# A change to a kernel

A Trainium2 kernel in Tile. Each change is traced through the code before it is run; then its result is given, and at the end why.

## The inputs

The reference program's inputs, by name, type and shape:

~~~text
x: float32 [16, 64, 256]
ctx_1024: float32 [16, 1601, 256]
L0_xattn_Wq: float32 [256, 256]
L0_xattn_bq: float32 [256]
L0_xattn_Wk: float32 [256, 256]
L0_xattn_bk: float32 [256]
L0_xattn_Wv: float32 [256, 256]
L0_xattn_bv: float32 [256]
L0_xattn_Wo: float32 [256, 256]
L0_xattn_bo: float32 [256]
L0_attn_weight_q: float32 [256, 256]
L0_attn_weight_k: float32 [256, 256]
L0_attn_weight_v: float32 [256, 256]
L0_attn_theta: float32 [256]
L0_ffn_in_proj_w: float32 [768, 256]
L0_ffn_in_proj_b: float32 [768]
L0_ffn_out_proj_w: float32 [256, 256]
L0_ffn_out_proj_b: float32 [256]
L0_ffn_ln1_g: float32 [256]
L0_ffn_ln1_b: float32 [256]
L0_ffn_ln2_g: float32 [256]
L0_ffn_ln2_b: float32 [256]
L0_ffn_wg: float32 [256, 8]
L0_ffn_w1: float32 [8, 256, 1024]
L0_ffn_b1: float32 [8, 1024]
L0_ffn_w2: float32 [8, 1024, 256]
L0_ffn_b2: float32 [8, 256]
L1_xattn_norm_w: float32 [256]
L1_xattn_norm_b: float32 [256]
L1_xattn_norm1_w: float32 [256]
L1_xattn_norm1_b: float32 [256]
L1_xattn_Wq: float32 [256, 256]
L1_xattn_bq: float32 [256]
L1_xattn_Wk: float32 [256, 256]
L1_xattn_bk: float32 [256]
L1_xattn_Wv: float32 [256, 256]
L1_xattn_bv: float32 [256]
L1_xattn_Wo: float32 [256, 256]
L1_xattn_bo: float32 [256]
L1_attn_input_weights: float32 [256, 256]
L1_attn_xis: float32 [256]
L1_attn_proj_matrix: float32 [256, 256]
L1_ffn_q_node_w: float32 [15, 256]
L1_ffn_q_node_b: float32 [15]
L1_ffn_q_w1: float32 [16, 256, 64]
L1_ffn_q_b1: float32 [16, 64]
L1_ffn_q_w2: float32 [16, 64, 256]
L1_ffn_q_b2: float32 [16, 256]
L1_ffn_k_node_w: float32 [15, 256]
L1_ffn_k_node_b: float32 [15]
L1_ffn_k_w1: float32 [16, 256, 64]
L1_ffn_k_b1: float32 [16, 64]
L1_ffn_k_w2: float32 [16, 64, 256]
L1_ffn_k_b2: float32 [16, 256]
L1_ffn_v_node_w: float32 [15, 256]
L1_ffn_v_node_b: float32 [15]
L1_ffn_v_w1: float32 [16, 256, 64]
L1_ffn_v_b1: float32 [16, 64]
L1_ffn_v_w2: float32 [16, 64, 256]
L1_ffn_v_b2: float32 [16, 256]
~~~

## The kernel

This version passes the check below. Parts that the changes do not touch are left out, as marked.

~~~python
import math
from contextlib import ExitStack
import concourse.bass as bass
import concourse.tile as tile
from concourse import mybir
from concourse._compat import with_exitstack
from concourse.masks import make_identity
F32 = mybir.dt.float32
I32 = mybir.dt.int32
AF = mybir.ActivationFunctionType
ALU = mybir.AluOpType
AX = mybir.AxisListType
PSUM = bass.MemoryType.PSUM
P = 128
D = 256
B = 16
NQ = 64
NT = B * NQ
NB = NT // P
S = 1601
NC = 13
TAIL = S - 12 * P
SCH = [(0, 512), (512, 512), (1024, 512), (1536, S - 1536)]
PARTS = [(0, 4, 4 * P), (4, 3, 3 * P), (7, 3, 3 * P), (10, 3, S - 10 * P)]
NPART = len(PARTS)
KEY_STEPS = ((1, 0), (3, 0), (3, 1), (1, 1), (2, 0), (2, 1), (0, 0), (0, 1))
TURN_STEPS = ((3, 0), (3, 1), (1, 0), (1, 1), (2, 0), (2, 1), (0, 0), (0, 1))
VALUE_STEPS = (2, 1, 1, 2, 2, 2, 2, 1)
NEG = -3.0e38
MASKED = -1.0e30
EPS = 1e-5
GAMMA = 0.96875
TOP_K = 32
NE = 8
CAP = NT // NE
FF = 1024
COLS = {}
# ... lines 38 to 47 left out
NCOLS = _at
ROWS = ("L0_xattn_bo", "mha_bv", "mha_bo", "ln1_g", "ln1_b", "ln2_g", "ln2_b",
        "L1_bq", "L1_bv", "L1_bo", "xis")
NODES = 15
NROWS = len(ROWS) * D + 3 * NODES
# ... lines 53 to 74 left out
):
    nc = tc.nc
    const = ctx.enter_context(tc.tile_pool(name="const", bufs=1))
    small = ctx.enter_context(tc.tile_pool(name="small", bufs=3))
    def load_square(pool, src, n, name):
        t = pool.tile([P, n, 2, D], F32, name=name, tag=name)
        nc.gpsimd.dma_start(
            out=t.rearrange("p n c o -> p (n c) o"),
            in_=src.rearrange("(m p) o -> p m o", p=P),
        )
        return t
    X = const.tile([P, NB, D], F32, name="X")
    for k0 in (0, 4):
# ... lines 88 to 91 left out
    cols = const.tile([P, NCOLS], F32, name="cols")
    rows = const.tile([P, NROWS], F32, name="rows")
    def col(name, i):
        at, n = COLS[name]
        assert i < n
        return cols[:, at + i : at + i + 1]
    def row(name):
        at = ROWS.index(name) * D
        return rows[:, at : at + D]
    ident = const.tile([P, P], F32, name="ident")
    make_identity(nc, ident)
    ones = const.tile([P, P], F32, name="ones")
    nc.gpsimd.memset(ones, 1.0)
    eps = const.tile([P, 1], F32, name="eps")
    nc.gpsimd.memset(eps, EPS)
    eps2 = const.tile([P, 1], F32, name="eps2")
    nc.gpsimd.memset(eps2, EPS * EPS)
    nc.scalar.activation(small.tile([P, 1], F32, name="root"), eps, AF.Sqrt)
    turn = [0]
    def evacuate(dst, src):
        turn[0] += 1
        if turn[0] % 2:
            nc.scalar.copy(dst, src)
        else:
            nc.vector.tensor_copy(dst, src)
    def moments(src, k0, n, scale=1.0, bias=eps):
        st = small.tile([P, NB, 6], F32, name="ln_st", tag="ln_st")
        mv = small.tile([P, NB, 2], F32, name="ln_mv", tag="ln_mv")
        for k in range(n):
            nc.vector.bn_stats(out=st[:, k, :], in_=src[:, k0 + k, :])
            nc.vector.bn_aggr(out=mv[:, k, :], in_=st[:, k, :])
        rstd = small.tile([P, NB], F32, name="ln_rstd", tag="ln_rstd")
        nc.scalar.activation(rstd[:, 0:n], mv[:, 0:n, 1], AF.Sqrt, bias=bias, scale=scale)
        nc.vector.reciprocal(rstd[:, 0:n], rstd[:, 0:n])
        return mv, rstd
    HALVES = ((0, 4), (4, 4))
    def layernorm(dst, src, scale=1.0, bias=eps, halves=HALVES):
        for k0, n in halves:
            mv, rstd = moments(src, k0, n, scale, bias)
            for k in range(n):
                nc.vector.tensor_scalar(
                    dst[:, k0 + k, :], src[:, k0 + k, :], mv[:, k, 0:1], rstd[:, k : k + 1],
                    ALU.subtract, ALU.mult,
                )
    def transposed(src, pool, write, halves=(0, 1)):
        for half in halves:
            for c in range(2):
                ps = pool.tile([P, 512], F32, name="ps_t", tag="mm")
                for j in range(4):
                    nc.tensor.transpose(
                        ps[:, j * P : (j + 1) * P],
                        src[:, half * 4 + j, c * P : (c + 1) * P],
                        ident,
                    )
                write(c, half, ps)
    def to_cols(dst):
        def write(c, half, ps):
            evacuate(dst[:, c, half * 512 : (half + 1) * 512], ps)
        return write
    def project_T(pool, w, src, write, halves=(0, 1)):
        for half in halves:
            for oc in range(2):
                ps = pool.tile([P, 512], F32, name="ps_p", tag="mm")
                for dc in range(2):
                    nc.tensor.matmul(
                        ps,
                        lhsT=w[:, dc, oc * P : (oc + 1) * P],
                        rhs=src[:, dc, half * 512 : (half + 1) * 512],
                        start=(dc == 0),
                        stop=(dc == 1),
                    )
                write(oc, half, ps)
    def project(pool, w, src, write):
        for k in range(NB):
            ps = pool.tile([P, D], F32, name="ps_n", tag="mm")
            for dc in range(2):
                nc.tensor.matmul(
                    ps,
                    lhsT=src[:, dc, k * P : (k + 1) * P],
                    rhs=w[:, dc, :],
                    start=(dc == 0),
                    stop=(dc == 1),
                )
            write(k, ps)
    def biased(dst, name):
        def write(oc, half, ps):
            nc.scalar.activation(
                dst[:, oc, half * 512 : (half + 1) * 512], ps, AF.Identity, bias=col(name, oc)
            )
        return write
    def load_mem(pool, b):
        t = pool.tile([P, NC, D], F32, name="memt", tag="memt")
        nc.sync.dma_start(
            out=t[:, 0:12, :], in_=mem[b, 0 : 12 * P, :].rearrange("(c p) d -> p c d", p=P)
        )
        nc.sync.dma_start(out=t[0:TAIL, 12, :], in_=mem[b, 12 * P : S, :])
        return t
    def chunk(c):
        return P if c < 12 else TAIL
    with ExitStack() as ph:
        wp = ph.enter_context(tc.tile_pool(name="x0_w", bufs=1))
        act = ph.enter_context(tc.tile_pool(name="x0_act", bufs=1))
        memp = ph.enter_context(tc.tile_pool(name="x0_mem", bufs=6))
        work = ph.enter_context(tc.tile_pool(name="x0_work", bufs=2))
        ps_s = ph.enter_context(tc.tile_pool(name="x0_ps_s", bufs=1, space=PSUM))
        ps_m = ph.enter_context(tc.tile_pool(name="x0_ps_m", bufs=3, space=PSUM))
        ps_u = ph.enter_context(tc.tile_pool(name="x0_ps_u", bufs=1, space=PSUM))
# ... lines 199 to 201 left out
        def turned_pair(k, mems, memTs):
            for h in range(2):
                mems.append(load_mem(memp, 2 * k + h))
                memTs.append(work.tile([P, 2, S], F32, name="mT", tag="mT"))
            for n0, n in SCH:
                for h in range(2):
                    for dc in range(2):
                        pt = ps_m.tile([P, 512], F32, name="pt", tag="mm")
# ... lines 210 to 218 left out
        xnT = act.tile([P, 2, NT], F32, name="xnT", tag="b")
        qT = act.tile([P, 2, NT], F32, name="qT", tag="c")
        qbk = act.tile([P, NB], F32, name="qbk", tag="qbk")
        qkTs = []
        latest = [None]
        def queries(half):
            xn = act.tile([P, NB // 2, D], F32, name="xn", tag=f"a{half}")
# ... lines 226 to 232 left out
            for c in range(2):
                pt = ps_m.tile([P, 512], F32, name="ps_t", tag="mm")
# ... lines 235 to 240 left out
            qkT = act.tile([P, 2, NT // 2], F32, name="qkT", tag=f"a{half}")
            qkTs.append(qkT)
            project_T(ps_m, wk, qT, lambda oc, _, ps: evacuate(qkT[:, oc, :], ps), (half,))
            ps = ps_m.tile([P, NB // 2], F32, name="ps_b", tag="mm")
# ... lines 245 to 257 left out
        for _ in turned_pair(0, first_mems, first_memTs):
            pass
        nc.sync.dma_start(out=rows, in_=rows_in.partition_broadcast(P))
        UT = act.tile([P, 2, NT], F32, name="UT", tag="b")
        def scored_pair(k, memTs, sco):
            sc = ps_s.tile([P, 2048], F32, name="sc", tag="sc")
# ... lines 264 to 279 left out
        def choose(sco):
            left = work.tile([P, S], F32, name="left", tag="left", bufs=1)
            pr = work.tile([P, S], F32, name="pr", tag="pr")
            top = small.tile([P, TOP_K], F32, name="top", tag="top")
            nmax = small.tile([P, 1], F32, name="nmax", tag="nmax")
# ... lines 285 to 292 left out
            e32 = small.tile([P, TOP_K], F32, name="e32", tag="e32")
            tot = small.tile([P, 1], F32, name="tot", tag="tot")
            nc.scalar.activation(e32, top, AF.Exp, bias=nmax, accum_out=tot)
            rtot = small.tile([P, 1], F32, name="rtot", tag="rtot")
# ... lines 297 to 301 left out
        def gather(k, mems, pr, rtot):
            aT = work.tile([P, NC, P], F32, name="aT", tag="aT", bufs=1)
            for c0 in range(0, NC, 4):
                pt = ps_m.tile([P, 512], F32, name="pt", tag="mm")
# ... lines 306 to 318 left out
            pu = ps_u.tile([P, D], F32, name="pu", tag="pu")
# ... lines 320 to 330 left out
            un = work.tile([P, D], F32, name="un", tag="un")
            nc.vector.tensor_scalar(un, pu, rtot, None, ALU.mult)
            pt = ps_m.tile([P, D], F32, name="pt2", tag="mm")
# ... lines 334 to 342 left out
        for k in range(NB + 2):
            last = gather(k - 2, *chosen.pop(k - 2)) if k >= 2 else iter(())
            if k < NB:
# ... lines 346 to 350 left out
                sco = work.tile([P, S], F32, name="sco", tag="sco", bufs=1)
# ... lines 352 to 361 left out
        cT = act.tile([P, 2, NT], F32, name="cT", tag="c")
        project_T(ps_m, wvT, UT, biased(cT, "L0_xattn_bv"))
        def add0(k, ps):
            nc.vector.tensor_tensor(X[:, k, :], X[:, k, :], row("L0_xattn_bo"), ALU.add)
            nc.vector.tensor_tensor(X[:, k, :], X[:, k, :], ps, ALU.add)
# ... lines 367 to 369 left out
    wp = x1.enter_context(tc.tile_pool(name="x1_w", bufs=1))
    memp = x1.enter_context(tc.tile_pool(name="x1_mem", bufs=2))
    kvp = x1.enter_context(tc.tile_pool(name="x1_kv", bufs=2))
    early = ExitStack()
    ps_early = early.enter_context(tc.tile_pool(name="x1_ps_e", bufs=2, space=PSUM))
    w_x = load_square(wp, w_x1, 4, "w_x")
    wq, wk, wv, wo = (w_x[:, i, :, :] for i in range(4))
    def normalise(mt):
        st = small.tile([P, NC, 6], F32, name="m_st", tag="m_st")
        mv = small.tile([P, NC, 2], F32, name="m_mv", tag="m_mv")
        nc.gpsimd.memset(mv[:, 12, :], 1.0)
        for c in range(NC):
            m = chunk(c)
            nc.vector.bn_stats(out=st[0:m, c, :], in_=mt[0:m, c, :])
            nc.vector.bn_aggr(out=mv[0:m, c, :], in_=st[0:m, c, :])
            yield
        sd = small.tile([P, NC], F32, name="m_sd", tag="m_sd")
        nc.scalar.activation(sd, mv[:, :, 1], AF.Sqrt, bias=eps)
        rstd = small.tile([P, NC], F32, name="m_rstd", tag="m_rstd")
        nc.vector.reciprocal(rstd, sd)
        nmean = small.tile([P, NC], F32, name="m_nmean", tag="m_nmean")
        nc.gpsimd.tensor_scalar(nmean, mv[:, :, 0], -1.0, None, ALU.mult)
        for c in range(NC):
            m = chunk(c)
            nc.gpsimd.tensor_scalar(
                mt[0:m, c, :], mt[0:m, c, :], nmean[0:m, c : c + 1], rstd[0:m, c : c + 1],
                ALU.add, ALU.mult,
            )
            yield
    def turned_mem(mt, mT, pool):
        for part, dc in TURN_STEPS:
            c0, nch, n = PARTS[part]
            pt = pool.tile([P, 512], F32, name="pt", tag="mm")
# ... lines 403 to 414 left out
    def new_mT():
        return kvp.tile([P, 2, S], F32, name="mT", tag="mT")
    def keys(mT, kT, pool):
        for part, oc in KEY_STEPS:
            c0, _, n = PARTS[part]
            n0 = c0 * P
            ps = pool.tile([P, 512], F32, name="ps_k", tag="mm")
# ... lines 422 to 434 left out
    def values(mT, v, pool, copy):
        c0 = 0
        for n in VALUE_STEPS:
            m = chunk(c0)
            ps = pool.tile([P, 2, D], F32, name="ps_v", tag="mm")
# ... lines 440 to 453 left out
    def new_kv(b):
        pool = kvs_of[b % 2]
        return (
            pool.tile([P, 2, S], F32, name="kT", tag="kT"),
            pool.tile([P, NC, D], F32, name="v", tag="v"),
        )
    mems, mTs, kvs, kvs_of = {}, {}, {}, {}
    def fetch(b):
        mems[b] = load_mem(memp, b)
        return normalise(mems[b])
    def run(steps):
        for _ in steps:
            pass
    kvs_of[0] = x1.enter_context(tc.tile_pool(name="x1_kv0", bufs=1))
    with ExitStack() as ph:
        wp = ph.enter_context(tc.tile_pool(name="rt_w", bufs=1))
        act = ph.enter_context(tc.tile_pool(name="rt_act", bufs=1))
        ps_m = ph.enter_context(tc.tile_pool(name="rt_ps", bufs=6, space=PSUM))
        w = load_square(wp, w_ret, 3, "w_ret")
        diff = act.tile([P, P], F32, name="diff")
# ... lines 474 to 477 left out
        decay = act.tile([P, P], F32, name="decay")
        nc.scalar.activation(decay, diff, AF.Exp, scale=math.log(GAMMA))
# ... lines 480 to 484 left out
        pos = act.tile([P, NQ], F32, name="pos")
# ... lines 486 to 489 left out
        thetas = act.tile([P, 2, NQ], F32, name="thetas")
# ... lines 491 to 495 left out
        xn = act.tile([P, NB, D], F32, name="xn")
        layernorm(xn, X)
        xnT = act.tile([P, 2, NT], F32, name="xnT")
        transposed(xn, ps_m, to_cols(xnT))
        def turned(dst):
            def write(oc, half, ps):
                nc.vector.tensor_tensor(
                    dst[:, oc, half * 512 : (half + 1) * 512].rearrange("p (b t) -> p b t", t=NQ),
                    ps.rearrange("p (b t) -> p b t", t=NQ),
                    thetas[:, oc, :].unsqueeze(1).to_broadcast([P, 8, NQ]),
                    ALU.mult,
                )
            return write
        qT = act.tile([P, 2, NT], F32, name="qT")
        kT = act.tile([P, 2, NT], F32, name="kT")
        v = act.tile([P, NB, D], F32, name="v")
# ... lines 512 to 514 left out
        sT = act.tile([P, NB, P], F32, name="sT")
        for g in range(2):
            ps = ps_m.tile([P, 4, P], F32, name="ps_r", tag="mm")
# ... lines 518 to 531 left out
        for k in range(NB):
            ps = ps_m.tile([P, D], F32, name="ps_o", tag="mm")
            nc.tensor.matmul(ps, lhsT=sT[:, k, :], rhs=v[:, k, :], start=True, stop=True)
            nc.vector.tensor_tensor(X[:, k, :], X[:, k, :], ps, ALU.add)
    with ExitStack() as ph:
        wp = ph.enter_context(tc.tile_pool(name="ff_w", bufs=1))
        keep = ph.enter_context(tc.tile_pool(name="ff_keep", bufs=1))
        dram = ph.enter_context(
            tc.tile_pool(name="ff_dram", bufs=1, space=bass.MemoryType.DRAM)
        )
        ps_m = ph.enter_context(tc.tile_pool(name="ff_ps", bufs=2, space=PSUM))
        w = load_square(wp, w_mha, 4, "w_mha")
        wg = wp.tile([P, 2, NE], F32, name="wg")
        nc.gpsimd.dma_start(out=wg, in_=w_gate.rearrange("(c p) e -> p c e", p=P))
        disp = dram.tile([2 * NT, D], F32, name="disp")
        done = dram.tile([NT, D], F32, name="done")
        zero = wp.tile([P, D], F32, name="zero")
        nc.gpsimd.memset(zero, 0.0)
        nc.sync.dma_start(
            out=disp[0:NT, :].rearrange("(e p) d -> p e d", p=P),
            in_=zero.unsqueeze(1).to_broadcast([P, NE, D]),
        )
        xa = keep.tile([P, NB, D], F32, name="xa")
        layernorm(xa, X)
        y1 = keep.tile([P, NB, D], F32, name="y1")
        with ExitStack() as sub:
            act = sub.enter_context(tc.tile_pool(name="mha_act", bufs=1))
            work = sub.enter_context(tc.tile_pool(name="mha_work", bufs=2))
            ps_e = sub.enter_context(tc.tile_pool(name="mha_ps_e", bufs=2, space=PSUM))
            ps_o = sub.enter_context(tc.tile_pool(name="mha_ps_o", bufs=2, space=PSUM))
            same = act.tile([P, 8, 16], F32, name="same")
# ... lines 563 to 572 left out
            xaT = act.tile([P, 2, NT], F32, name="xaT")
            def by_position(c, half, ps):
                evacuate(
                    xaT[:, c, :].rearrange("p (n l) -> p l n", l=B)[:, half * 8 : (half + 1) * 8, :],
                    ps.rearrange("p (l n) -> p l n", n=NQ),
                )
            transposed(xa, ps_m, by_position)
            qT = act.tile([P, 2, NT], F32, name="qT")
            kT = act.tile([P, 2, NT], F32, name="kT")
            v = act.tile([P, NB, D], F32, name="v")
# ... lines 583 to 588 left out
            oT = act.tile([P, 2, NT], F32, name="oT")
            for gg in range(NB // 2):
                aTs = []
                for par, pool in ((0, ps_e), (1, ps_o)):
                    ps = pool.tile([P, 4, P], F32, name="ps_h", tag="sc")
# ... lines 594 to 603 left out
                    sm = work.tile([P, 4, P], F32, name="sm", tag=f"sm{par}")
                    nc.vector.scalar_tensor_tensor(sm, ps, 0.125, same4, ALU.mult, ALU.add)
                    mx = small.tile([P, 4], F32, name="mx", tag="mx")
# ... lines 607 to 611 left out
                    su = small.tile([P, 4], F32, name="su", tag="su")
                    nc.vector.reduce_sum(out=su, in_=sm, axis=AX.X)
                    rs = small.tile([P, 4], F32, name="rs", tag="rs")
# ... lines 615 to 618 left out
                    pt = ps_m.tile([P, 4, P], F32, name="pt", tag="mm")
                    for i in range(4):
                        nc.tensor.transpose(pt[:, i, :], sm[:, i, :], ident)
                    aT = work.tile([P, 4, P], F32, name="aT", tag=f"aT{par}")
                    evacuate(aT, pt)
                    aTs.append(aT)
                po = ps_m.tile([P, 2, 2, P], F32, name="po", tag="mm")
# ... lines 626 to 641 left out
            def add_mha(k, ps):
                nc.vector.tensor_tensor(xa[:, k, :], xa[:, k, :], row("mha_bo"), ALU.add)
                nc.vector.tensor_tensor(xa[:, k, :], xa[:, k, :], ps, ALU.add)
            project(ps_m, w[:, 3, :, :], oT, add_mha)
        def scaled(dst, src, g, then):
            for k0, n in HALVES:
                mv, rstd = moments(src, k0, n)
                for k in range(n):
                    nc.vector.scalar_tensor_tensor(
                        dst[:, k0 + k, :], src[:, k0 + k, :], mv[:, k, 0:1], row(g),
                        ALU.subtract, ALU.mult,
                    )
                    then(k0 + k, rstd[:, k : k + 1])
        def shifted(k, rstd):
            nc.vector.scalar_tensor_tensor(
                y1[:, k, :], y1[:, k, :], rstd, row("ln1_b"), ALU.mult, ALU.add
            )
        scaled(y1, xa, "ln1_g", shifted)
# ... lines 660 to 662 left out
        with ExitStack() as sub:
            act = sub.enter_context(tc.tile_pool(name="moe_act", bufs=1))
            work = sub.enter_context(tc.tile_pool(name="moe_work", bufs=2))
            ew = sub.enter_context(tc.tile_pool(name="moe_ew", bufs=2))
            ps_x = sub.enter_context(tc.tile_pool(name="moe_ps", bufs=4, space=PSUM))
            def load_expert(e):
                w1 = ew.tile([P, 2, FF], F32, name="w1", tag="w1")
                nc.sync.dma_start(out=w1, in_=moe_w1[e].rearrange("(c p) f -> p c f", p=P))
                w2 = ew.tile([P, 8, D], F32, name="w2", tag="w2")
                nc.sync.dma_start(out=w2, in_=moe_w2[e].rearrange("(c p) d -> p c d", p=P))
                b2 = ew.tile([1, D], F32, name="b2", tag="b2")
                nc.sync.dma_start(out=b2, in_=moe_b2[e : e + 1, :])
                return w1, w2, b2
            experts = {e: load_expert(e) for e in range(2)}
            spare = act.tile([P, NB], F32, name="spare")
# ... lines 678 to 681 left out
            rank = act.tile([P, NE], F32, name="rank")
# ... lines 683 to 686 left out
            before = act.tile([P, P], F32, name="before")
# ... lines 688 to 692 left out
            y1T = act.tile([P, 2, NT], F32, name="y1T", tag="y1T")
            transposed(y1, ps_x, to_cols(y1T))
            ps = ps_x.tile([P, NB, NE], F32, name="ps_g", tag="mm")
# ... lines 696 to 705 left out
            gates = act.tile(wide, F32, name="gates")
            mx = act.tile([P, NB], F32, name="gmx")
            nc.vector.reduce_max(out=mx, in_=ps, axis=AX.X)
            nc.vector.tensor_tensor(gates, ps, mx.unsqueeze(2).to_broadcast(wide), ALU.subtract)
            nc.scalar.activation(gates, gates, AF.Exp)
            gs = act.tile([P, NB], F32, name="gs")
            nc.vector.reduce_sum(out=gs, in_=gates, axis=AX.X)
            nc.vector.reciprocal(gs, gs)
            nc.vector.tensor_tensor(gates, gates, gs.unsqueeze(2).to_broadcast(wide), ALU.mult)
            gval = act.tile([P, NB], F32, name="gval")
            nc.vector.reduce_max(out=gval, in_=gates, axis=AX.X)
            ranks = rank.unsqueeze(1).to_broadcast(wide)
            cand = act.tile(wide, F32, name="cand")
            nc.vector.tensor_tensor(cand, gates, gval.unsqueeze(2).to_broadcast(wide), ALU.is_equal)
            nc.vector.tensor_tensor(cand, cand, ranks, ALU.mult)
            first = act.tile([P, NB], F32, name="first")
            nc.vector.reduce_max(out=first, in_=cand, axis=AX.X)
            mask = act.tile(wide, F32, name="mask")
            nc.vector.tensor_tensor(mask, first.unsqueeze(2).to_broadcast(wide), ranks, ALU.is_equal)
            ps = ps_x.tile([P, NB, NE], F32, name="ps_c", tag="mm")
# ... lines 726 to 735 left out
            loc = act.tile([P, NB], F32, name="loc")
            nc.vector.reduce_sum(out=loc, in_=cand, axis=AX.X)
            slot = act.tile([P, NB], F32, name="slot")
            nc.vector.tensor_scalar(slot, first, -float(CAP), float(NE * CAP), ALU.mult, ALU.add)
            nc.vector.tensor_tensor(slot, slot, loc, ALU.add)
            fits = act.tile([P, NB], F32, name="fits")
            nc.vector.tensor_scalar(fits, loc, float(CAP), None, ALU.is_lt)
            nc.vector.tensor_tensor(slot, slot, spare, ALU.subtract)
            nc.vector.tensor_tensor(slot, slot, fits, ALU.mult)
            nc.vector.tensor_tensor(slot, slot, spare, ALU.add)
            to_row = act.tile([P, NB], I32, name="to_row")
            nc.vector.tensor_copy(to_row, slot)
            nc.vector.tensor_scalar(slot, slot, float(NT - 1), None, ALU.min)
            from_row = act.tile([P, NB], I32, name="from_row")
            nc.vector.tensor_copy(from_row, slot)
            nc.vector.tensor_tensor(gval, gval, fits, ALU.mult)
            dsp = act.tile([P, NE, D], F32, name="dsp", tag="y1T")
            for k in range(NB):
                nc.gpsimd.indirect_dma_start(
                    out=disp, out_offset=bass.IndirectOffsetOnAxis(ap=to_row[:, k : k + 1], axis=0),
                    in_=y1[:, k, :], in_offset=None,
                )
            nc.sync.dma_start(out=dsp, in_=disp[0:NT, :].rearrange("(e p) d -> p e d", p=P))
            dT = act.tile([P, 2, NT], F32, name="dT")
            transposed(dsp, ps_x, to_cols(dT))
            b1_at = COLS["moe_b1"][0]
            for e in range(NE):
                w1, w2, b2 = experts.pop(e) if e in experts else load_expert(e)
                hT = work.tile([P, 8, CAP], F32, name="hT", tag="hT")
                for g in range(2):
                    ps = ps_x.tile([P, 4, CAP], F32, name="ps_h", tag="mm")
# ... lines 767 to 781 left out
                ps = ps_x.tile([P, D], F32, name="ps_y", tag="mm")
                for f in range(8):
                    nc.tensor.matmul(
                        ps, lhsT=hT[:, f, :], rhs=w2[:, f, :], start=(f == 0), stop=False
                    )
                nc.tensor.matmul(ps, lhsT=ones[0:1, :], rhs=b2, start=False, stop=True)
                ye = work.tile([P, D], F32, name="ye", tag="ye")
                nc.scalar.copy(ye, ps)
                nc.scalar.dma_start(out=done[e * CAP : (e + 1) * CAP, :], in_=ye)
            for k in range(NB):
                back = work.tile([P, D], F32, name="back", tag="back", bufs=4)
                nc.gpsimd.indirect_dma_start(
                    out=back, out_offset=None, in_=done,
                    in_offset=bass.IndirectOffsetOnAxis(ap=from_row[:, k : k + 1], axis=0),
                )
                nc.vector.scalar_tensor_tensor(
                    y1[:, k, :], back, gval[:, k : k + 1], y1[:, k, :], ALU.mult, ALU.add
                )
        def joined(k, rstd):
            nc.vector.scalar_tensor_tensor(
                X[:, k, :], xa[:, k, :], rstd, X[:, k, :], ALU.mult, ALU.add
            )
        scaled(xa, y1, "ln2_g", joined)
# ... lines 805 to 816 left out
    with x1 as ph:
        kvs_of[1] = ph.enter_context(tc.tile_pool(name="x1_kv1", bufs=1))
        act = ph.enter_context(tc.tile_pool(name="x1_act", bufs=1))
        work = ph.enter_context(tc.tile_pool(name="x1_work", bufs=2))
        dram = ph.enter_context(
            tc.tile_pool(name="x1_dram", bufs=1, space=bass.MemoryType.DRAM)
        )
        ps_s = ph.enter_context(tc.tile_pool(name="x1_ps_s", bufs=1, space=PSUM))
        ps_m = ph.enter_context(tc.tile_pool(name="x1_ps_m", bufs=4, space=PSUM))
        even = act.tile([P, 1], F32, name="even")
# ... lines 827 to 829 left out
        odd = act.tile([P, 1], F32, name="odd")
        nc.vector.tensor_scalar(odd, even, -1.0, 0.25, ALU.mult, ALU.add)
        halves = (even, odd)
        hbias = act.tile([P, 2, 2], F32, name="hbias")
        for oc in range(2):
            for h in range(2):
                nc.vector.tensor_tensor(
                    hbias[:, oc, h : h + 1], col("L1_bq", oc), halves[h], ALU.mult
                )
        qn = act.tile([P, NB, D], F32, name="qn", tag="b")
        layernorm(qn, X, 1.0 + EPS, eps2)
        qnT = act.tile([P, 2, NT], F32, name="qnT", tag="a")
        def normed(dst, wname, bname):
            def write(c, half, ps):
                nc.scalar.activation(
                    dst[:, c, half * 512 : (half + 1) * 512], ps, AF.Identity,
                    bias=col(bname, c), scale=col(wname, c),
                )
            return write
        transposed(qn, ps_m, normed(qnT, "L1_norm_w", "L1_norm_b"))
        qh = act.tile([P, 2, B, 2, NQ], F32, name="qh", tag="qh")
        def head_pairs(oc, half, ps):
            for h in range(2):
                nc.scalar.activation(
                    qh[:, oc, half * 8 : (half + 1) * 8, h, :],
                    ps.rearrange("p (b q) -> p b q", q=NQ),
                    AF.Identity, bias=hbias[:, oc, h : h + 1], scale=halves[h],
                )
        project_T(ps_m, wq, qnT, head_pairs)
        bqv = act.tile([P, D], F32, name="bqv")
        nc.gpsimd.tensor_tensor(bqv, row("L1_bq"), row("L1_bv"), ALU.add)
        qnat = act.tile([P, NB, D], F32, name="qnat", tag="b")
        project(
            ps_m, wq, qnT,
            lambda k, ps: nc.vector.tensor_tensor(qnat[:, k, :], ps, bqv, ALU.add),
        )
        o = act.tile([P, NB, D], F32, name="o", tag="a")
        def score(b, oc, part, kT):
            c0, nch, n = PARTS[part]
            scs = [ps_s.tile([P, 512], F32, name=f"sc{j}", tag=f"sc{j}") for j in range(4)]
            for j in range(4):
                rs = slice(32 * j, 32 * j + 32)
                nc.tensor.matmul(
                    scs[j][:, 0:n],
                    lhsT=qh[rs, oc, b, :, :],
                    rhs=kT[rs, oc, c0 * P : c0 * P + n],
                    start=True,
                    stop=True,
                )
            return scs
        def exponent(j, oc, part, sc, nmax, tot):
            n = PARTS[part][2]
            blk = oc * 4 + j
            nm = nmax[:, blk, part : part + 1]
            nc.vector.reduce_max(out=nm, in_=sc[:, 0:n], axis=AX.X, negate=True)
            aj = work.tile([P, 512], F32, name="a", tag=f"a{j}", bufs=2)
            nc.scalar.activation(
                aj[:, 0:n], sc[:, 0:n], AF.Exp, bias=nm, accum_out=tot[:, blk, part : part + 1]
            )
            return aj
        def turn_over(part, a):
            c0, nch, n = PARTS[part]
            aTs = []
            for c in range(nch):
                m = chunk(c0 + c)
                pt = ps_m.tile([P, 512], F32, name="pt", tag="mm")
                for j in range(4):
                    nc.tensor.transpose(
                        pt[0:m, j * P : (j + 1) * P], a[j][:, c * P : c * P + m], ident
                    )
                aT = work.tile([P, 512], F32, name="aT", tag="aT", bufs=5)
                if c == 1:
                    nc.scalar.copy(aT[0:m, :], pt[0:m, :])
                else:
                    nc.vector.tensor_copy(aT[0:m, :], pt[0:m, :])
                aTs.append(aT)
            return aTs
        def weigh(oc, part, aTs, v, pos):
            c0, nch, n = PARTS[part]
            po = ps_m.tile([P, P], F32, name="po", tag="mm")
            for c in range(nch):
# ... lines 911 to 921 left out
        by_head = dram.tile([B, 16, NQ, 16], F32, name="by_head")
        def collect(b, pos, nmax, tot):
            k, lo = b // 2, (b % 2) * NQ
            wide = [P, 8, NPART]
            low = small.tile([P, 8], F32, name="low", tag="low")
            nc.vector.tensor_reduce(out=low, in_=nmax, axis=AX.X, op=ALU.min)
            wt = small.tile(wide, F32, name="wt", tag="wt")
# ... lines 929 to 931 left out
            parts = work.tile([P, NPART, 8, 16], F32, name="parts", tag="parts", bufs=1)
            yield
            low = small.tile([P, 8], F32, name="low", tag="low")
# ... lines 935 to 938 left out
            for a0 in range(0, NPART, 2):
                pt = ps_m.tile([P, 512], F32, name="pt3", tag="mm")
# ... lines 941 to 954 left out
            both = work.tile([P, 2, 8, 16], F32, name="both", tag="both", bufs=1)
# ... lines 956 to 969 left out
        units = [(b, part, oc) for b in range(B) for part in range(NPART) for oc in range(2)]
# ... lines 971 to 974 left out
        with tc.manual_schedule(engines=order):
            for u in range(len(units) + 1):
                now = units[u] if u < len(units) else None
                if now is not None and now[1:] == (0, 0):
                    b = now[0]
                    pos = work.tile([P, NPART, 2, P], F32, name="pos", tag="pos", bufs=2)
                    nmax = small.tile([P, 8, NPART], F32, name="nmax", tag="nmax")
                    tot = small.tile([P, 8, NPART], F32, name="tot", tag="tot")
# ... lines 983 to 991 left out
                    if b + 3 < B:
                        norms = fetch(b + 3)
                if now is not None:
                    b, part, oc = now
                    kT, _, _, nmax, tot = state[b]
                    scs = score(b, oc, part, kT)
                next(made_k, None)
                new = []
                for j in range(4):
                    if now is not None:
                        new.append(exponent(j, oc, part, scs[j], nmax, tot))
                    if j == 1:
                        next(made_k, None)
                if u > 0:
                    aTs = turn_over(units[u - 1][1], a)
                next(made_v, None)
                if u % 8 in (1, 2, 3):
                    next(joining, None)
                if u % 8 >= 3:
                    for _ in range(4):
                        next(norms, None)
                if u % 8 == 7:
                    run(norms)
                next(turns, None)
                if u > 0:
                    last = units[u - 1]
# ... lines 1018 to 1025 left out
        oh = act.tile([P, NB, D], F32, name="oh", tag="qh")
# ... lines 1027 to 1030 left out
        on = act.tile([P, NB, D], F32, name="on", tag="b")
        layernorm(on, oh)
        onT = act.tile([P, 2, NT], F32, name="onT", tag="a")
# ... lines 1034 to 1042 left out
    fw = ctx.enter_context(tc.tile_pool(name="fff_w", bufs=1))
    rf_w = load_square(fw, w_rf, 2, "w_rf")
    nodes = fw.tile([P, 2, 3 * NODES], F32, name="nodes")
    nc.gpsimd.dma_start(out=nodes, in_=node_wT.rearrange("(c p) n -> p c n", p=P))
    fw1 = fw.tile([P, 3, 2, NT], F32, name="fw1")
    fw2 = fw.tile([P, 3, 8, D], F32, name="fw2")
# ... lines 1049 to 1051 left out
    fb2 = fw.tile([16, 3, D], F32, name="fb2")
    nc.gpsimd.dma_start(out=fb2, in_=fff_b2.rearrange("f l o -> l f o"))
    with ExitStack() as ph:
        act = ph.enter_context(tc.tile_pool(name="rf_act", bufs=1))
        ps_m = ph.enter_context(tc.tile_pool(name="rf_ps", bufs=6, space=PSUM))
        iwT, gT = rf_w[:, 0, :, :], rf_w[:, 1, :, :]
        nc.vector.tensor_tensor(gT, gT, row("xis").unsqueeze(1).to_broadcast([P, 2, D]), ALU.mult)
        nab = act.tile([1, D], F32, name="nab")
# ... lines 1060 to 1062 left out
        xn = act.tile([P, NB, D], F32, name="xn")
        layernorm(xn, X)
        xnT = act.tile([P, 2, NT], F32, name="xnT")
        transposed(xn, ps_m, to_cols(xnT))
        sq = act.tile([P, 2, NT], F32, name="sq")
        nrm = act.tile([1, NT], F32, name="nrm")
        def features(dst, src, n):
            nc.scalar.activation(sq[:, :, 0:n], src, AF.Square)
            for n0 in range(0, n, 512):
                nn = min(512, n - n0)
                ps = ps_m.tile([1, 512], F32, name="ps_q", tag="mm")
# ... lines 1074 to 1079 left out
                for rc in range(2):
                    pf = ps_m.tile([P, 512], F32, name="pf", tag="mm")
# ... lines 1082 to 1096 left out
        wfT = act.tile([P, 2, D], F32, name="wfT")
        features(wfT, iwT, D)
        fT = act.tile([P, 2, NT], F32, name="fT")
# ... lines 1100 to 1106 left out
    with ExitStack() as ph:
        act = ph.enter_context(tc.tile_pool(name="ft_act", bufs=1))
        work = ph.enter_context(tc.tile_pool(name="ft_work", bufs=3))
        hid = ph.enter_context(tc.tile_pool(name="ft_hid", bufs=2))
        ps_m = ph.enter_context(tc.tile_pool(name="ft_ps", bufs=6, space=PSUM))
        node = act.tile([P, NODES], F32, name="node")
# ... lines 1113 to 1116 left out
        leaf_no = act.tile([16, 1], F32, name="leaf_no")
# ... lines 1118 to 1121 left out
        leaf_of = act.tile([P, 8], F32, name="leaf_of")
# ... lines 1123 to 1127 left out
        probs = act.tile([P, NB, P], F32, name="probs")
        nc.gpsimd.memset(probs, 0.0)
        xn = act.tile([P, NB, D], F32, name="xn")
        layernorm(xn, X)
        xnT = act.tile([P, 2, NT], F32, name="xnT")
        transposed(xn, ps_m, to_cols(xnT))
        n3 = 3 * NODES
        ps = ps_m.tile([P, NB, n3], F32, name="ps_t2", tag="mm")
# ... lines 1136 to 1144 left out
        way = act.tile([P, NB * 3, NODES], F32, name="way")
# ... lines 1146 to 1151 left out
        cur = act.tile([P, NB * 3], F32, name="cur")
        bit = act.tile([P, NB * 3], F32, name="bit")
        at = act.tile(wide, F32, name="at")
        nc.vector.tensor_scalar(cur, way[:, :, 0], 1.0, None, ALU.add)
        for _ in range(3):
# ... lines 1157 to 1166 left out
        qT = act.tile([P, 2, NT], F32, name="qT")
        kT = act.tile([P, 2, NT], F32, name="kT")
        v = act.tile([P, NB, D], F32, name="v")
        for f, name in enumerate("qkv"):
            leafb = work.tile([P, NT], F32, name="leafb", tag="leafb", bufs=2)
            sel = work.tile([16, NT], F32, name="sel", tag="sel", bufs=2)
            for half in range(2):
                ps = ps_m.tile([P, 4, P], F32, name="ps_l", tag="mm")
                for j in range(4):
                    k = half * 4 + j
                    dg = work.tile([P, P], F32, name="dg", tag="dg")
# ... lines 1178 to 1183 left out
            for half in range(2):
                cs = slice(half * 512, (half + 1) * 512)
                hT = hid.tile([P, 8, 512], F32, name="hT", tag="hT")
                for m in range(8):
                    ps = ps_m.tile([P, 512], F32, name="ps_h", tag="mm")
# ... lines 1189 to 1196 left out
                    r = work.tile([P, 512], F32, name="r", tag="r")
# ... lines 1198 to 1202 left out
                if name != "v":
                    for oc in range(2):
                        ocs = slice(oc * P, (oc + 1) * P)
                        ps = ps_m.tile([P, 512], F32, name="ps_o2", tag="mm")
# ... lines 1207 to 1215 left out
                else:
                    for j in range(4):
                        k = half * 4 + j
                        ps = ps_m.tile([P, D], F32, name="ps_v", tag="mm")
# ... lines 1220 to 1229 left out
        ps = ps_m.tile([P, NB, NQ], F32, name="ps_s", tag="mm")
# ... lines 1231 to 1241 left out
        mx = act.tile([P, NB], F32, name="mx")
        nc.vector.reduce_max(out=mx, in_=ps, axis=AX.X)
        sm = act.tile([P, NB, NQ], F32, name="sm")
# ... lines 1245 to 1250 left out
        rs = act.tile([P, NB], F32, name="rs")
        nc.vector.reduce_sum(out=rs, in_=probs, axis=AX.X)
        nc.vector.reciprocal(rs, rs)
        aT = act.tile([P, NB, P], F32, name="aT")
        for g in range(2):
            pt = ps_m.tile([P, 4, P], F32, name="pt", tag="mm")
# ... lines 1257 to 1259 left out
        for k in range(NB):
            ps = ps_m.tile([P, D], F32, name="ps_f", tag="mm")
            nc.tensor.matmul(ps, lhsT=aT[:, k, :], rhs=v[:, k, :], start=True, stop=True)
            y = work.tile([P, D], F32, name="y", tag="y")
# ... lines 1264 to 1269 left out
    def by_partition(v):
        return np.reshape(v, (-1, P)).T
# ... lines 1272 to 1321 left out
def kernel(**inputs):
# ... lines 1323 to 1327 left out
    for name, a in _laid_out({k: np.asarray(v) for k, v in inputs.items()}).items():
        a = np.ascontiguousarray(a)
        arrays[f"in_{name}_dram"] = a
        args.append(
            nc.dram_tensor(
# ... lines 1333 to 1335 left out
    args.append(nc.dram_tensor("out_0_dram", (NT, D), F32, kind="ExternalOutput").ap())
# ... lines 1337 to 1341 left out
~~~

## The check

Each version is built for the chip and then run in the instruction-level simulator with its race detector on. The run must end, and the outputs must be finite and agree with the reference within bounds. A version can fail by a data race, a semaphore race, a deadlock, NaN or inf, wrong values, a read of memory that it has not written, or a refusal by the build. The simulator fills memory that was never written with NaN and refuses most reads of bytes that still belong to an earlier tile. Tile gives a tile its slot at its first write; tiles of one tag take their slots in the order in which the code first writes them, while other ready work may be reordered; a deadlock over slots is found when the kernel is built.

## Change 1, to the kernel above

~~~diff
--- before.py
+++ after.py
@@ -125,10 +125,21 @@
         nc.vector.reciprocal(rstd[:, 0:n], rstd[:, 0:n])
         return mv, rstd
     HALVES = ((0, 4), (4, 4))
-    def layernorm(dst, src, scale=1.0, bias=eps, halves=HALVES):
+    def layernorm(dst, src, scale=1.0, bias=eps, halves=HALVES, shared=False):
         for k0, n in halves:
             mv, rstd = moments(src, k0, n, scale, bias)
+            if shared:
+                off = small.tile([P, NB], F32, name="ln_off", tag="ln_off")
+                nc.vector.scalar_tensor_tensor(
+                    off[:, 0:n], mv[:, 0:n, 0], -1.0, rstd[:, 0:n], ALU.mult, ALU.mult
+                )
             for k in range(n):
+                if shared and k % 2:
+                    nc.scalar.activation(
+                        dst[:, k0 + k, :], src[:, k0 + k, :], AF.Identity,
+                        bias=off[:, k : k + 1], scale=rstd[:, k : k + 1],
+                    )
+                    continue
                 nc.vector.tensor_scalar(
                     dst[:, k0 + k, :], src[:, k0 + k, :], mv[:, k, 0:1], rstd[:, k : k + 1],
                     ALU.subtract, ALU.mult,
@@ -161,8 +172,8 @@
                         stop=(dc == 1),
                     )
                 write(oc, half, ps)
-    def project(pool, w, src, write):
-        for k in range(NB):
+    def project(pool, w, src, write, blocks=range(NB)):
+        for k in blocks:
             ps = pool.tile([P, D], F32, name="ps_n", tag="mm")
             for dc in range(2):
                 nc.tensor.matmul(
@@ -383,10 +394,18 @@
             nc.vector.bn_stats(out=st[0:m, c, :], in_=mt[0:m, c, :])
             nc.vector.bn_aggr(out=mv[0:m, c, :], in_=st[0:m, c, :])
             yield
-        sd = small.tile([P, NC], F32, name="m_sd", tag="m_sd")
-        nc.scalar.activation(sd, mv[:, :, 1], AF.Sqrt, bias=eps)
-        rstd = small.tile([P, NC], F32, name="m_rstd", tag="m_rstd")
-        nc.vector.reciprocal(rstd, sd)
+        var = small.tile([P, NC], F32, name="m_var", tag="m_var", bufs=2)
+        nc.gpsimd.tensor_scalar(var, mv[:, :, 1], EPS, None, ALU.add)
+        rstd = small.tile([P, NC], F32, name="m_rstd", tag="m_rstd", bufs=2)
+        nc.gpsimd.tensor_scalar(
+            rstd.bitcast(I32), var.bitcast(I32), -0.5, float(0x5F3759DF), ALU.mult, ALU.add
+        )
+        sq = small.tile([P, NC], F32, name="m_sq", tag="m_sq", bufs=2)
+        for _ in range(3):
+            nc.gpsimd.tensor_tensor(sq, rstd, rstd, ALU.mult)
+            nc.gpsimd.tensor_tensor(sq, sq, var, ALU.mult)
+            nc.gpsimd.tensor_scalar(sq, sq, -0.5, 1.5, ALU.mult, ALU.add)
+            nc.gpsimd.tensor_tensor(rstd, rstd, sq, ALU.mult)
         nmean = small.tile([P, NC], F32, name="m_nmean", tag="m_nmean")
         nc.gpsimd.tensor_scalar(nmean, mv[:, :, 0], -1.0, None, ALU.mult)
         for c in range(NC):
@@ -554,6 +573,8 @@
         xa = keep.tile([P, NB, D], F32, name="xa")
         layernorm(xa, X)
         y1 = keep.tile([P, NB, D], F32, name="y1")
+        gval = keep.tile([P, NB], F32, name="gval")
+        from_row = keep.tile([P, NB], I32, name="from_row")
         with ExitStack() as sub:
             act = sub.enter_context(tc.tile_pool(name="mha_act", bufs=1))
             work = sub.enter_context(tc.tile_pool(name="mha_work", bufs=2))
@@ -643,8 +664,8 @@
                 nc.vector.tensor_tensor(xa[:, k, :], xa[:, k, :], row("mha_bo"), ALU.add)
                 nc.vector.tensor_tensor(xa[:, k, :], xa[:, k, :], ps, ALU.add)
             project(ps_m, w[:, 3, :, :], oT, add_mha)
-        def scaled(dst, src, g, then):
-            for k0, n in HALVES:
+        def scaled(dst, src, g, then, halves=HALVES):
+            for k0, n in halves:
                 mv, rstd = moments(src, k0, n)
                 for k in range(n):
                     nc.vector.scalar_tensor_tensor(
@@ -712,7 +733,6 @@
             nc.vector.reduce_sum(out=gs, in_=gates, axis=AX.X)
             nc.vector.reciprocal(gs, gs)
             nc.vector.tensor_tensor(gates, gates, gs.unsqueeze(2).to_broadcast(wide), ALU.mult)
-            gval = act.tile([P, NB], F32, name="gval")
             nc.vector.reduce_max(out=gval, in_=gates, axis=AX.X)
             ranks = rank.unsqueeze(1).to_broadcast(wide)
             cand = act.tile(wide, F32, name="cand")
@@ -746,16 +766,30 @@
             to_row = act.tile([P, NB], I32, name="to_row")
             nc.vector.tensor_copy(to_row, slot)
             nc.vector.tensor_scalar(slot, slot, float(NT - 1), None, ALU.min)
-            from_row = act.tile([P, NB], I32, name="from_row")
             nc.vector.tensor_copy(from_row, slot)
             nc.vector.tensor_tensor(gval, gval, fits, ALU.mult)
             dsp = act.tile([P, NE, D], F32, name="dsp", tag="y1T")
+            sent = []
             for k in range(NB):
-                nc.gpsimd.indirect_dma_start(
+                sent.append(nc.gpsimd.indirect_dma_start(
                     out=disp, out_offset=bass.IndirectOffsetOnAxis(ap=to_row[:, k : k + 1], axis=0),
                     in_=y1[:, k, :], in_offset=None,
-                )
-            nc.sync.dma_start(out=dsp, in_=disp[0:NT, :].rearrange("(e p) d -> p e d", p=P))
+                ).ins)
+                for other in sent[:-1]:
+                    tc.declare_no_dep(sent[-1], other, reason="rows of disp")
+            for queue, (e0, n) in zip((nc.sync, nc.scalar), HALVES):
+                read = queue.dma_start(
+                    out=dsp[:, e0 : e0 + n, :],
+                    in_=disp[e0 * P : (e0 + n) * P, :].rearrange("(e p) d -> p e d", p=P),
+                ).ins
+                for one in sent:
+                    tc.add_manual_dep(
+                        read, one.name,
+                        mybir.DependencyInfo(
+                            mybir.DependencyClass.Sync, mybir.DependencyReason.DATA
+                        ),
+                        reason="rows of disp",
+                    )
             dT = act.tile([P, 2, NT], F32, name="dT")
             transposed(dsp, ps_x, to_cols(dT))
             b1_at = COLS["moe_b1"][0]
@@ -788,20 +822,21 @@
                 ye = work.tile([P, D], F32, name="ye", tag="ye")
                 nc.scalar.copy(ye, ps)
                 nc.scalar.dma_start(out=done[e * CAP : (e + 1) * CAP, :], in_=ye)
-            for k in range(NB):
-                back = work.tile([P, D], F32, name="back", tag="back", bufs=4)
-                nc.gpsimd.indirect_dma_start(
-                    out=back, out_offset=None, in_=done,
-                    in_offset=bass.IndirectOffsetOnAxis(ap=from_row[:, k : k + 1], axis=0),
-                )
+            def joined(k, rstd):
                 nc.vector.scalar_tensor_tensor(
-                    y1[:, k, :], back, gval[:, k : k + 1], y1[:, k, :], ALU.mult, ALU.add
-                )
-        def joined(k, rstd):
-            nc.vector.scalar_tensor_tensor(
-                X[:, k, :], xa[:, k, :], rstd, X[:, k, :], ALU.mult, ALU.add
-            )
-        scaled(xa, y1, "ln2_g", joined)
+                    X[:, k, :], xa[:, k, :], rstd, X[:, k, :], ALU.mult, ALU.add
+                )
+            for half in HALVES:
+                for k in range(half[0], half[0] + half[1]):
+                    back = work.tile([P, D], F32, name="back", tag="back", bufs=4)
+                    nc.gpsimd.indirect_dma_start(
+                        out=back, out_offset=None, in_=done,
+                        in_offset=bass.IndirectOffsetOnAxis(ap=from_row[:, k : k + 1], axis=0),
+                    )
+                    nc.vector.scalar_tensor_tensor(
+                        y1[:, k, :], back, gval[:, k : k + 1], y1[:, k, :], ALU.mult, ALU.add
+                    )
+                scaled(xa, y1, "ln2_g", joined, (half,))
     for b in range(2):
         run(fetch(b))
     for b in range(2):
@@ -837,7 +872,9 @@
                     hbias[:, oc, h : h + 1], col("L1_bq", oc), halves[h], ALU.mult
                 )
         qn = act.tile([P, NB, D], F32, name="qn", tag="b")
-        layernorm(qn, X, 1.0 + EPS, eps2)
+        with tc.high_priority():
+            layernorm(qn, X, 1.0 + EPS, eps2, HALVES[0:1], True)
+        layernorm(qn, X, 1.0 + EPS, eps2, HALVES[1:2], True)
         qnT = act.tile([P, 2, NT], F32, name="qnT", tag="a")
         def normed(dst, wname, bname):
             def write(c, half, ps):
@@ -846,7 +883,6 @@
                     bias=col(bname, c), scale=col(wname, c),
                 )
             return write
-        transposed(qn, ps_m, normed(qnT, "L1_norm_w", "L1_norm_b"))
         qh = act.tile([P, 2, B, 2, NQ], F32, name="qh", tag="qh")
         def head_pairs(oc, half, ps):
             for h in range(2):
@@ -855,14 +891,17 @@
                     ps.rearrange("p (b q) -> p b q", q=NQ),
                     AF.Identity, bias=hbias[:, oc, h : h + 1], scale=halves[h],
                 )
-        project_T(ps_m, wq, qnT, head_pairs)
         bqv = act.tile([P, D], F32, name="bqv")
         nc.gpsimd.tensor_tensor(bqv, row("L1_bq"), row("L1_bv"), ALU.add)
         qnat = act.tile([P, NB, D], F32, name="qnat", tag="b")
-        project(
-            ps_m, wq, qnT,
-            lambda k, ps: nc.vector.tensor_tensor(qnat[:, k, :], ps, bqv, ALU.add),
-        )
+        for half, (k0, n) in enumerate(HALVES):
+            transposed(qn, ps_m, normed(qnT, "L1_norm_w", "L1_norm_b"), (half,))
+            project_T(ps_m, wq, qnT, head_pairs, (half,))
+            project(
+                ps_m, wq, qnT,
+                lambda k, ps: nc.vector.tensor_tensor(qnat[:, k, :], ps, bqv, ALU.add),
+                range(k0, k0 + n),
+            )
         o = act.tile([P, NB, D], F32, name="o", tag="a")
         def score(b, oc, part, kT):
             c0, nch, n = PARTS[part]
@@ -877,17 +916,20 @@
                     stop=True,
                 )
             return scs
-        def exponent(j, oc, part, sc, nmax, tot):
+        def negmax(j, oc, part, sc, nmax):
+            n = PARTS[part][2]
+            nm = nmax[:, oc * 4 + j, part : part + 1]
+            nc.vector.reduce_max(out=nm, in_=sc[:, 0:n], axis=AX.X, negate=True)
+            return nm
+        def exponent(j, oc, part, sc, nm, tot):
             n = PARTS[part][2]
             blk = oc * 4 + j
-            nm = nmax[:, blk, part : part + 1]
-            nc.vector.reduce_max(out=nm, in_=sc[:, 0:n], axis=AX.X, negate=True)
             aj = work.tile([P, 512], F32, name="a", tag=f"a{j}", bufs=2)
             nc.scalar.activation(
                 aj[:, 0:n], sc[:, 0:n], AF.Exp, bias=nm, accum_out=tot[:, blk, part : part + 1]
             )
             return aj
-        def turn_over(part, a):
+        def turn_over(part, a, then):
             c0, nch, n = PARTS[part]
             aTs = []
             for c in range(nch):
@@ -900,6 +942,7 @@
                 aT = work.tile([P, 512], F32, name="aT", tag="aT", bufs=5)
                 if c == 1:
                     nc.scalar.copy(aT[0:m, :], pt[0:m, :])
+                    then()
                 else:
                     nc.vector.tensor_copy(aT[0:m, :], pt[0:m, :])
                 aTs.append(aT)
@@ -996,14 +1039,21 @@
                     kT, _, _, nmax, tot = state[b]
                     scs = score(b, oc, part, kT)
                 next(made_k, None)
-                new = []
-                for j in range(4):
+                new, nms = [], []
+                if now is not None:
+                    for j in range(4):
+                        nms.append(negmax(j, oc, part, scs[j], nmax))
+                def weights(j):
                     if now is not None:
-                        new.append(exponent(j, oc, part, scs[j], nmax, tot))
-                    if j == 1:
-                        next(made_k, None)
+                        new.append(exponent(j, oc, part, scs[j], nms[j], tot))
+                weights(0)
+                next(made_k, None)
+                weights(1)
+                weights(2)
                 if u > 0:
-                    aTs = turn_over(units[u - 1][1], a)
+                    aTs = turn_over(units[u - 1][1], a, lambda: weights(3))
+                else:
+                    weights(3)
                 next(made_v, None)
                 if u % 8 in (1, 2, 3):
                     next(joining, None)
~~~

### Trace

1. The hunks, in order.
- `layernorm` gains `shared`: new `small` tag `ln_off`; odd blocks go to ScalarE as Identity with `bias=off`, `scale=rstd`.
- `project` gains `blocks`.
- `normalise`: Sqrt and reciprocal become a GpSimd bit-trick seed plus three Newton steps; tags `m_var`, `m_rstd`, `m_sq`, bufs 2.
- `gval`, `from_row` move to `keep`.
- `scaled` gains `halves`.
- Scatters into `disp` lose their mutual dependencies; the read of `disp` splits over two queues with manual edges.
- The call of `scaled` and `joined` move inside `sub`; `scaled` and the gather now go per half.
- `layernorm(qn, ...)` per half, the first under `high_priority`.
- `transposed(qn)`, `project_T` and `project` into `qnat` interleave per half; `qn` and `qnat` both carry tag "b" in `x1_act`.
- `exponent` splits into `negmax` and `exponent`; `turn_over` calls `then()` at `c == 1`.
- The unit loop reorders the four exponentials.

2. Slots of tag "b". The pool is `tc.tile_pool(name="x1_act", bufs=1)`, so the tag has one slot. `qn = act.tile([P, NB, D], F32, name="qn", tag="b")` holds it from its first write. `qnat = act.tile([P, NB, D], F32, name="qnat", tag="b")` needs it at its first write, and gets it only when every access of `qn` has finished. Before the change, `transposed(qn, ...)` covered both halves, blocks 0 to 7, before any write of `qnat`.

3. The new loop by hand.
- half 0, k0 0, n 4: `transposed` reads `qn[:, 0..3, :]` through two `ps_t` tiles and writes `qnT[:, c, 0:512]`. `project_T` takes two `ps_p` tiles and writes `qh[:, oc, 0:8, ...]`. `project` with `range(0, 4)` takes four `ps_n` tiles, for k = 0, 1, 2, 3. Each is read by `nc.vector.tensor_tensor(qnat[:, k, :], ps, bqv, ALU.add)`.
- half 1, k0 4: `transposed` reads `src[:, half * 4 + j, ...]`, blocks 4 to 7 of `qn`, into new `ps_t` tiles of tag "mm".
So the first write of `qnat` (k = 0) now stands in the code before the last reads of `qn`.

4. Can the half-1 transposes run ahead of the blocked `qnat` write and free the slot? Their input is ready once the second `layernorm` ends. Their output needs a slot of tag "mm" in `x1_ps_m`, `bufs=4`. Tiles of one tag are first written in code order. The order on "mm" is ps_t, ps_t, ps_p, ps_p, ps_n(0), ps_n(1), ps_n(2), ps_n(3), then ps_t of half 1. The first four are released after their ScalarE reads, which depend on nothing blocked. The four `ps_n` then take all four slots. Each is released only after its VectorE add into `qnat`.

5. The cycle. The add for k = 0 waits for the "b" slot. The "b" slot waits for the transposes of `qn` blocks 4 to 7. Those wait for an "mm" slot. All four "mm" slots are held by `ps_n(0..3)`, whose only readers are the adds into `qnat`. With three blocks per half or five slots one bank would remain; here n = 4 equals bufs = 4. `high_priority` touches only the first `layernorm` and frees neither slot. The tile definitions, the pool sizes and the loop are all printed. This cycle holds on every schedule and is a slot deadlock, found at build.

6. Is there a refusal while tracing that would come before scheduling? New operands, checked one by one.
- `scalar_tensor_tensor(off, mv[:, 0:n, 0], -1.0, rstd, mult, mult)`: two fp32 SBUF inputs, both starting at partition 0, the same quadrant.
- `activation` with `[P, 1]` bias and scale in SBUF: the Trainium skill, ScalarE: Activation LUTs, allows both as per-partition pointer operands.
- The GpSimd lines use only `small` tiles in SBUF, with no PSUM operand. Whether `tensor_scalar` on `bitcast(I32)` views with float immediates is accepted on GpSimd, the Trainium skill does not say; it is a possible refusal.
- `declare_no_dep`, `high_priority` and `.ins` are builder calls whose acceptance is not shown by the printed lines.

7. Values of `shared`. `off = (mean * -1) * rstd`, and the activation gives `src * rstd + off`, equal to `(src - mean) * rstd`. Columns 0:4 of `off` are written before `off[:, k : k + 1]` is read for k = 1, 3. Two `ln_off` tiles fit in three slots.

8. Values of `normalise`. The seed is `-0.5 * bits + 0x5F3759DF`. Computed in fp32, numbers near 1.6e9 round to steps of 128, a relative error near 1e-5 in the seed, small against its 3.5 % error. Three Newton steps take 3.5e-2 to about 2e-3, 5e-6, then rounding level. Tail rows: TAIL = 1601 − 1536 = 65, and `nc.gpsimd.memset(mv[:, 12, :], 1.0)` fills rows 65 to 127 of chunk 12, so `var` reads written data. Each step reads the partitions that the same core wrote.

9. The scatters. `out=disp` names all 2048 rows in each of eight DMAs, now unordered among themselves. Tokens that fit get `expert * 128 + loc`; the rest get `spare`, whose lines are left out, so row uniqueness cannot be confirmed. A race report on overlapping rows is possible at run time. The reads cover rows 0:512 and 512:1024; beside their read-after-write on `disp`, each carries a manual Sync edge with every scatter, which has to order it after all eight now that the scatters are unordered among themselves. The documented form is `add_manual_dep(from_inst, to_inst.name, ...)`, and the call passes `read` first; if that meant read before scatter, it would close a second cycle, again a deadlock. `dsp` shares tag "y1T" with `y1T`, whose readers come earlier and do not depend on `dsp`.

10. The gather. `gval` is written by `reduce_max` and `from_row` by `tensor_copy` before the reads, under the same names. `back` has four slots for four blocks per half, each released by its add. `scaled(xa, y1, "ln2_g", joined, (half,))` reads only blocks k0 to k0+3 of `y1`, which were just updated. `moments` indexes by `k0 + k`, so half (4, 4) is right.

11. The unit loop. `PARTS` has 4, 3, 3, 3 chunks, so `c == 1` occurs once per `turn_over` and `weights(3)` runs once; at u = 0 the else branch runs it, and at u = 128 `now` is None and nothing is appended. `new` is filled in order 0 to 3. Tag `a3` has two slots: the old tile, still read at c = 2, 3, and the new one. `sc{j}` is freed by its exponential within the unit. The engine `order`, `keys` and `weigh` are left out, so the manual schedule is not traced further.

12. Weighing. The cycle of step 5 between tag "b" (one slot) and tag "mm" (four slots, four `ps_n`) is certain and rests on printed lines; it is met at build, before any simulation. A trace-time refusal of the int32 GpSimd line (step 6) would come earlier but is only possible. The race on `disp` (step 9) needs a run that is not reached. The forecast is a deadlock found when the kernel is built.

Verdict before the run: it deadlocks (chance of passing: 4 in 100).

### Result

The version deadlocked.

~~~text
DeadlockException: Deadlock detected!
Tile m_mv_5839 (needed by I-5840, InstMemset from kernel.py::391) is waiting for a slot of tag 'm_mv' (without tag= or offset=, a tile's tag is its name) of pool 'small' (bufs=3); all of that tag's slots are held by m_mv_3802, m_mv_4481, m_mv_5160.
Tile memt_4168 (needed by I-4169, InstDMACopy from kernel.py::195) is waiting for a slot of tag 'memt' (without tag= or offset=, a tile's tag is its name) of pool 'x1_mem' (bufs=2); all of that tag's slots are held by memt_3287, memt_3555.
Tile qnat_3468 (needed by I-3494, InstTensorTensor from kernel.py::902) is waiting for a slot of tag 'b' of pool 'x1_act' (bufs=1); all of that tag's slots are held by qn_3425.
Tile ps_t_3507 (needed by I-3508, InstMatmult from kernel.py::152) is waiting for a slot of tag 'mm' of pool 'x1_ps_m' (bufs=4); all of that tag's slots are held by ps_n_3491, ps_n_3495, ps_n_3499, ps_n_3503.
If the tiles on a line above must be live at the same time, raise bufs= for their tag or give some of them another tag.
  line 1387, in kernel: with tile.TileContext(nc) as tc:
~~~

## Trying a fix

Step 5 found it: `qnat_3468` waits for tag "b", held by `qn_3425`, while `ps_t_3507` waits for "mm", held by the four `ps_n` tiles. The `memt` and `m_mv` lines likely follow. All transposes of `qn` must precede the first `project`; no extra memory is then needed.

~~~diff
--- before.py
+++ after.py
@@ -895,7 +895,8 @@
         nc.gpsimd.tensor_tensor(bqv, row("L1_bq"), row("L1_bv"), ALU.add)
         qnat = act.tile([P, NB, D], F32, name="qnat", tag="b")
-        for half, (k0, n) in enumerate(HALVES):
+        for half in range(2):
             transposed(qn, ps_m, normed(qnT, "L1_norm_w", "L1_norm_b"), (half,))
             project_T(ps_m, wq, qnT, head_pairs, (half,))
+        for k0, n in HALVES:
             project(
                 ps_m, wq, qnT,
~~~

Both halves of `transposed` and `project_T` now come before any `ps_n`, and their writes go to `qnT` and `qh`, so `qn` can leave tag "b" before `qnat` needs it. No tile or space is added. The first halves still overlap. What remains is risk the deadlock hid: the unordered scatters into `disp` under the race detector, the manual schedule with its left-out lines, and the bit-trick values. None looks certain, so passing is likelier than not. Chance of passing: 82 in 100.

The patched version passed the check.

The run confirms the cure in the simulator; the patched version was not run on a chip. Both halves of `transposed` and `project_T` now stand before `project`, which gives up placing the half-0 `project` ahead of the half-1 transposes. "All transposes of `qn` must precede the first `project`" is too strong: three `ps_n` tiles ahead would leave one "mm" slot. A separate tag for `qnat` is another place to mend, its space unchecked.

## Why change 1 failed

Rule, from the check: a tile gets its slot at its first write, and tiles of one tag are first written in code order. So the instructions that read the older tile must be able to get every slot they need, here PSUM slots for the transposes, while the newer tile's first write still waits. The original kernel shared the same one-slot tag safely, because all eight blocks of `qn` were transposed before `project` began. `qnat` gets that slot only when every access of `qn` has finished, the reads of blocks 4 to 7 included.

On a chip. The build stops while the instructions are being ordered, so no program exists and nothing reaches a chip.

The trace in hindsight. Step 5 decided it, built on the "mm" order of step 4. The result settles step 6: tracing accepted the int32 GpSimd line and the builder calls. The patched version leaves the `disp` edges of step 9 in place and passes, so they close no cycle and drew no race report in the simulator. Steps 9 (`spare`) and 11 (`order`, `keys`, `weigh`) rested on left-out lines.

To carry over. When a change moves the first write of a tile ahead of the last reads of the tile whose slot it needs, check that those reads can still obtain every slot they need while that write waits. Here, count the `ps_n` tiles that stand before those reads and are freed only by a write of the newer tile, against the `bufs` of their own tag "mm".
